# A change to a kernel

A Trainium2 kernel in raw Bass. Each change is traced through the code before it is run; then its result is given, and at the end why.

## The reference

~~~python
import numpy as np
import jax
import jax.numpy as jnp
def _softmax(x, axis=-1):
    return jax.nn.softmax(x, axis=axis)
def _gelu(x):
    return jax.nn.gelu(x, approximate=True)
def _silu(x):
    return jax.nn.silu(x)
def _sigmoid(x):
    return jax.nn.sigmoid(x)
def _layernorm(x, axis=-1, eps=1e-05):
    m = jnp.mean(x, axis=axis, keepdims=True)
    v = jnp.var(x, axis=axis, keepdims=True)
    return (x - m) / jnp.sqrt(v + eps)
def _scatter_add(tgt, idx, src, axis=0):
    return tgt.at[idx].add(src)
def _segment_sum(src, seg, n):
    return jax.ops.segment_sum(src, seg, n)
kernel_name = 'mk_adj_ffn_d1_adj_r2_06478b'
def setup_inputs(seed: int=0):
    np.random.seed(seed)
    _w = jnp.asarray
    def _rec_inputs():
        import jax
        import jax.numpy as jnp
        _gk = jax.random.key(seed)
        x = -0.0002928 + 1 * jax.random.normal(jax.random.fold_in(_gk, 1), (16, 512, 256), jnp.float32)
        _a = jax.random.bernoulli(jax.random.fold_in(_gk, 2), 0.03125, (16, 512, 512))
        _a = jnp.logical_or(_a, jnp.swapaxes(_a, -1, -2))
        _a = jnp.logical_or(_a, jnp.eye(512, dtype=bool))
        adj = _a.astype(jnp.int32)
        return (x, adj)
    x, adj = _rec_inputs()
    def _L0_gnn_setup():
        import jax, jax.numpy as jnp
        import numpy as np
        B, N, H, NH = (8, 512, 256, 8)
        DK = H // NH
        key = jax.random.key(seed)
        ks = jax.random.split(key, 6)
        x = jax.random.normal(ks[0], (B, N, H), dtype=jnp.float32)
        adj = jax.random.randint(ks[1], (B, N, N), 0, 2, dtype=jnp.int32)
        adj = jnp.maximum(adj, jnp.eye(N, dtype=jnp.int32)[None])
        s = 1.0 / np.sqrt(H)
        Wq = jax.random.normal(ks[2], (H, H), dtype=jnp.float32) * s
        Wk = jax.random.normal(ks[3], (H, H), dtype=jnp.float32) * s
        Wv = jax.random.normal(ks[4], (H, H), dtype=jnp.float32) * s
        Wg = jax.random.normal(ks[5], (H, 2 * H), dtype=jnp.float32) * (1.0 / np.sqrt(2 * H))
        bg = jnp.zeros((H,), dtype=jnp.float32)
        return {'x': x, 'adj': adj, 'Wq': Wq, 'Wk': Wk, 'Wv': Wv, 'Wg': Wg, 'bg': bg}
    _L0_gnn_all = _L0_gnn_setup()
    _L0_gnn_in = {k: v for k, v in _L0_gnn_all.items() if k in ('Wq', 'Wk', 'Wv', 'Wg', 'bg')}
    del _L0_gnn_all
    def _L0_ffn_setup():
        import jax, jax.numpy as jnp
        import numpy as np
        B, T, H = (2, 1024, 256)
        E, K, INTER = (8, 2, 512)
        key = jax.random.key(seed)
        ks = jax.random.split(key, 8)
        s_h = 1.0 / np.sqrt(H)
        s_i = 1.0 / np.sqrt(INTER)
        return {'x': jax.random.normal(ks[0], (B, T, H), dtype=jnp.float32), 'router_w': jax.random.normal(ks[1], (H, E), dtype=jnp.float32) * s_h, 'Wg': jax.random.normal(ks[2], (E, H, INTER), dtype=jnp.float32) * s_h, 'Wu': jax.random.normal(ks[3], (E, H, INTER), dtype=jnp.float32) * s_h, 'Wd': jax.random.normal(ks[4], (E, INTER, H), dtype=jnp.float32) * s_i, 'Sg': jax.random.normal(ks[5], (H, INTER), dtype=jnp.float32) * s_h, 'Su': jax.random.normal(ks[6], (H, INTER), dtype=jnp.float32) * s_h, 'Sd': jax.random.normal(ks[7], (INTER, H), dtype=jnp.float32) * s_i}
    _L0_ffn_all = _L0_ffn_setup()
    _L0_ffn_in = {k: v for k, v in _L0_ffn_all.items() if k in ('router_w', 'Wg', 'Wu', 'Wd', 'Sg', 'Su', 'Sd')}
    del _L0_ffn_all
    return {'x': x, 'adj': adj, 'L0_gnn_Wq': _L0_gnn_in['Wq'], 'L0_gnn_Wk': _L0_gnn_in['Wk'], 'L0_gnn_Wv': _L0_gnn_in['Wv'], 'L0_gnn_Wg': _L0_gnn_in['Wg'], 'L0_gnn_bg': _L0_gnn_in['bg'], 'L0_ffn_router_w': _L0_ffn_in['router_w'], 'L0_ffn_Wg': _L0_ffn_in['Wg'], 'L0_ffn_Wu': _L0_ffn_in['Wu'], 'L0_ffn_Wd': _L0_ffn_in['Wd'], 'L0_ffn_Sg': _L0_ffn_in['Sg'], 'L0_ffn_Su': _L0_ffn_in['Su'], 'L0_ffn_Sd': _L0_ffn_in['Sd']}
def reference(x, adj, L0_gnn_Wq, L0_gnn_Wk, L0_gnn_Wv, L0_gnn_Wg, L0_gnn_bg, L0_ffn_router_w, L0_ffn_Wg, L0_ffn_Wu, L0_ffn_Wd, L0_ffn_Sg, L0_ffn_Su, L0_ffn_Sd):
    import jax
    import jax.numpy as jnp
    def _L0_gnn_ref(x, adj, Wq, Wk, Wv, Wg, bg):
        import jax, jax.numpy as jnp
        import numpy as np
        B, N, H, NH = (8, 512, 256, 8)
        DK = H // NH
        b, n, h = x.shape
        q = (x @ Wq.T).reshape(b, n, NH, DK)
        k = (x @ Wk.T).reshape(b, n, NH, DK)
        v = (x @ Wv.T).reshape(b, n, NH, DK)
        scores = jnp.einsum('bqhd,bkhd->bhqk', q, k) / jnp.sqrt(jnp.float32(DK))
        mask = (adj != 0)[:, None, :, :]
        scores = jnp.where(mask, scores, -jnp.inf)
        attn = jax.nn.softmax(scores, axis=-1)
        c = jnp.einsum('bhqk,bkhd->bqhd', attn, v).reshape(b, n, h)
        gate = jax.nn.sigmoid(jnp.concatenate([c, x], axis=2) @ Wg.T + bg)
        return gate * x + (1.0 - gate) * c
    def _L0_ffn_ref(x, router_w, Wg, Wu, Wd, Sg, Su, Sd):
        import jax, jax.numpy as jnp
        import numpy as np
        B, T, H = (2, 1024, 256)
        E, K, INTER = (8, 2, 512)
        b, t, h = x.shape
        flat = x.reshape(b * t, h)
        n = flat.shape[0]
        full_scores = jax.nn.softmax(flat @ router_w, axis=-1)
        w, idx = jax.lax.top_k(full_scores, K)
        w = w / jnp.sum(w, axis=-1, keepdims=True)
        cw = jnp.zeros((n, E), dtype=flat.dtype).at[jnp.arange(n)[:, None], idx].add(w)
        g = jnp.einsum('nh,ehi->eni', flat, Wg)
        u = jnp.einsum('nh,ehi->eni', flat, Wu)
        y = jnp.einsum('eni,eih->enh', jax.nn.silu(g) * u, Wd)
        out = jnp.einsum('ne,enh->nh', cw, y)
        out = out + jax.nn.silu(flat @ Sg) * (flat @ Su) @ Sd
        return out.reshape(b, t, h)
    x = x + _L0_gnn_ref(_layernorm(x, axis=-1), adj, L0_gnn_Wq, L0_gnn_Wk, L0_gnn_Wv, L0_gnn_Wg, L0_gnn_bg)
    x = x + _L0_ffn_ref(_layernorm(x, axis=-1), L0_ffn_router_w, L0_ffn_Wg, L0_ffn_Wu, L0_ffn_Wd, L0_ffn_Sg, L0_ffn_Su, L0_ffn_Sd)
    return x
_drawn_inputs = setup_inputs
def setup_inputs(seed=0):
    import zlib
    import numpy as np
    out = dict(_drawn_inputs(seed))
    spreads = {'L0_gnn_bg': (0.0, 0.27)}
    factors = {}
    for name, (base, spread) in spreads.items():
        noise = np.random.default_rng([zlib.crc32(name.encode()), seed]).standard_normal(out[name].shape)
        drawn = base * np.exp(spread * noise) if base else spread * noise
        out[name] = jnp.asarray(drawn.astype(out[name].dtype))
    for name, factor in factors.items():
        out[name] = (out[name] * factor).astype(out[name].dtype)
    return out
~~~

## The kernel

This version passes the check below. Parts that the changes do not touch are left out, as marked.

~~~python
from collections import namedtuple
from contextlib import ExitStack
import concourse.bass as bass
from concourse import mybir
P = 128
F32 = mybir.dt.float32
F32R = mybir.dt.float32r
# ... lines 8 to 13 stand in the diff
LN_EPS = 1e-5
MASKED = -1e30
BLOCK = 512
XW = 256 + 4
UNIT_AT = {"L0": 0, "M0": 1, "Q1": 2, "K1": 4, "V0": 6, "V1": 8, "C0": 10, "C1": 11, "R0": 12, "Z0": 14, "Z1": 15, "Z2": 16,
           "Z3": 17, "P0": 18, "P1": 19, "Q0": 22, "K0": 24, "X0": 29, "X1": 30}
HALVES = "QKV"
ACT_AT = {"exp": 5}
DVE_AT = {"choose": 3, "mark": 4, "weigh": 6, "place": 14, "stat": 12, "var": 12, "bias0": 4, "bias1": 16, "gate": (17, 19),
          "x1": (18, 20), "stat2": (19, 21), "var2": 23}
# ... lines 24 to 37 left out
def seam(nb, slots, count, slot, step, prepare=None):
# ... lines 39 to 47 left out
    for n in range(count):
        for q in range(4):
            step(n, q)
            if 4 * n + q < len(groups):
# ... lines 52 to 58 stand in the diff
    DK = D // NH
    KF = D // P
    HPT = P // DK
    SCALE = float(DK) ** -0.5
# ... lines 63 to 68 left out
    RING = 8
    GRP = 4
    TB_ = 2 * GRP
    HALF = 2 * P
    POS = NH * NT
    if True:
        def sb(name, shape, dt=F32):
            return held.enter_context(nc.sbuf_tensor(name, shape, dt))
        def sem(name):
            return sems.enter_context(nc.semaphore(name))
        S = banks[0:2]
        T = banks[2:4]
        C = banks[4]
# ... lines 82 to 100 left out
        ct = [sb(f"ct{i}", [P, N]) for i in range(2)]
        nmax = sb("nmax", [P, RING])
# ... lines 103 to 105 left out
        ct_h = sb("ct_h", [P, KF, N], F32R)
        ct_l = sb("ct_l", [P, KF, N], F32R)
# ... lines 108 to 114 stand in the diff
        bgh = sb("bgh", [P, D], F32R)
        bg2 = sb("bg2", [P, D], F32R)
        pick2 = sb("pick2", [P, P], F32R)
        rw = sb("rw", [P, KF, E])
        rw_wide = sb("rw_wide", [P, KF, DK])
# ... lines 120 to 125 left out
        tok_i = sb("tok_i", [P, NT], I32)
# ... lines 127 to 132 left out
        mv2 = sb("mv2", [P, NT, 2])
# ... lines 134 to 136 left out
        rstd2 = sb("rstd2", [P, NT])
# ... lines 138 to 141 left out
        ef = sb("ef", [P, NT, 2])
# ... lines 143 to 160 left out
        g_full = sem("g_full")
# ... lines 162 to 178 left out
        s_xn2 = sem("s_xn2")
        s_st = sem("s_st")
        s_rt = sem("s_rt")
        s_el = sem("s_el")
        s_rt0 = sem("s_rt0")
# ... lines 184 to 189 stand in the diff
        RT_EF = RT_IX + 1
        RT_OH = RT_EF + 1
# ... lines 192 to 218 left out
        def has(b, name, att, pre, post):
            kind = name[0]
# ... lines 221 to 224 left out
        def unit(b, name):
            return (b + 1) * NU + ORDER.index(name)
# ... lines 227 to 234 left out
        def behind(b, p, lag, att):
            if p >= lag:
                return b, p - lag, att
            before = att if not isinstance(b, int) else 0 < b <= NB
# ... lines 239 to 241 left out
        def pieces(b, p):
            if b == NB and p == UNIT_AT["R0"]:
                return [u for u in PIECES[p] if u[0] != "R0"]
# ... lines 245 to 252 stand in the diff
            m, j = r // HPT, r % HPT
            for rows in part:
# ... lines 255 to 340 left out
        def tensor(pe):
# ... lines 342 to 346 left out
            def turn(out, src, kf):
                for i in range(NT):
                    last = pe.transpose(out[:, P * i:P * i + P], src[:, i, P * kf:P * kf + P], ident[:, :])
                return last
            def do_unit(b, par, name, piece, end):
# ... lines 352 to 366 left out
                if name[0] == "P":
                    pe.wait_ge(s_xn, B * NT + NT)
                    last = turn(o, xn, k)
                elif name[0] in "QK":
# ... lines 371 to 374 left out
                    xs = s if k == 0 else 1 - s
                    c0 = (D if name[0] == "K" else 0) + P * k
                    last = split(o[:, :], wqkv_h[:, piece, c0:c0 + P], wqkv_l[:, piece, c0:c0 + P],
                                 xt_h[xs][:, piece, :], xt_l[xs][:, piece, :], piece == 0, piece == KF - 1)
                elif name[0] == "V":
                    i = 2 * k + piece
                    for kf in range(KF):
                        last = split(o[:, D * piece:D * piece + D], xt_h[1 - s][:, kf, P * i:P * i + P],
                                     xt_l[1 - s][:, kf, P * i:P * i + P], wqkv_h[:, kf, 2 * D:],
                                     wqkv_l[:, kf, 2 * D:], kf == 0, kf == KF - 1)
                elif name[0] == "C":
                    pe.wait_ge(s_norm, A * 2 + 2)
                    last = turn(o, c_tok, k)
                elif name[0] == "Z":
# ... lines 389 to 395 left out
                    for kf in range(KF):
                        pe.wait_ge(g_free, unit(b, f"C{kf}") + 1)
                        last = split(o[:, 0:D], ct_h[:, kf, tok], ct_l[:, kf, tok],
                                     wg_h[:, kf, :], wg_l[:, kf, :], False, kf == KF - 1)
                elif name[0] == "X":
                    pe.wait_ge(s_xn2, A * NT + NT)
                    last = turn(o, xn2, k)
# ... lines 403 to 412 left out
                elif name[0] == "R":
# ... lines 414 to 419 left out
                    last = pe.matmul(oe, ones_b[:, :], msum[:, :].rearrange("p (o e) -> p o e", o=1)
# ... lines 421 to 423 left out
            def at(b, p):
# ... lines 425 to 436 left out
                if was:
# ... lines 438 to 441 left out
                    for kt in range(NT):
                        last = pe.transpose(T[ep % 2][:, P * kt:P * kt + P],
# ... lines 444 to 452 left out
                if was and ep % TB_ == 0:
# ... lines 454 to 459 left out
                    for kt in range(NT):
                        for j in range(GRP):
                            last = pe.matmul(C[DK * j:DK * j + DK, HALF * r:HALF * r + HALF],
# ... lines 463 to 466 left out
                if was and ep % 16 == 0:
                    g = ep // 16
                    pe.wait_ge(s_ct, eb * 2 + g + 1)
                    for i in range(NT):
                        last = pe.transpose(C[:, P * i:P * i + P], ct[g][:, P * i:P * i + P], ident[:, :])
# ... lines 472 to 560 left out
        def vector(dve):
# ... lines 562 to 567 left out
            def split_qkv():
                dve.wait_ge(s_set, 3)
                dve.tensor_tensor(wqkv_l[:, 0, :], zf[:, 0:3 * D], f32(wqkv_h[:, 0, :]), ALU.subtract).then_inc(s_lo, 1)
                dve.tensor_tensor(wqkv_l[:, 1, :], df[:, 0:3 * D], f32(wqkv_h[:, 1, :]), ALU.subtract).then_inc(s_lo, 1)
# ... lines 572 to 578 stand in the diff
                dve.tensor_copy(bgh[:, :], bgt[:, :]).then_inc(s_set, 1)
                dve.wait_ge(s_pick, 2)
                dve.tensor_copy(rw_wide[:, :, 0:E], rw[:, :, :]).then_inc(s_pick, 1)
                dve.wait_ge(s_set, 5)
                dve.tensor_tensor(wg_l[:, :, :], x1[:, :, :], f32(wg_h[:, :, :]), ALU.subtract).then_inc(s_lo, 1)
                dve.tensor_tensor(bg2[:, :], bgt[:, :], f32(bgh[:, :]), ALU.subtract).then_inc(s_lo, 1)
# ... lines 585 to 682 left out
            def mark(A):
# ... lines 684 to 686 left out
                dve.tensor_tensor(oh, ef[:, :, :].rearrange("p i (k o) -> p (i k) o", o=1)
                                  .to_broadcast([P, 2 * NT, E]),
                                  iota_e[:, :].rearrange("p (o e) -> p o e", o=1)
                                  .to_broadcast([P, 2 * NT, E]), ALU.is_equal).then_inc(s_rt, 1)
                dve.wait_ge(s_rt, rt + RT_OH)
                ohk = oh.rearrange("p (i k) e -> p i k e", k=2)
                dve.tensor_tensor(mb[:, :, :], ohk[:, :, 0, :], ohk[:, :, 1, :], ALU.add).then_inc(s_rt, 1)
                dve.tensor_tensor(dl[:, :], mx8[:, :, 1], mx8[:, :, 0], ALU.subtract).then_inc(s_rt, 1)
                dve.wait_ge(s_rt, rt + RT_MB)
                dve.tensor_reduce(msd[:, :], mb[:, :, :].rearrange("p i e -> p e i"), AX_X,
# ... lines 697 to 711 stand in the diff
                dve.wait_ge(g_full, unit(b, "R0") + 1)
                low(b, par, "R0")
                dve.tensor_tensor(msum[:, :], msum[:, :], msd[:, :], ALU.add).then_inc(s_rt, 1)
                dve.wait_ge(g_free, unit(b, "R0") + 1)
                oh = onehot[:, :, :].rearrange("p (i k) e -> p i k e", k=2)
                dve.tensor_tensor(pick[:, :, :, :], oh, posb[:, :, :].rearrange("p i (o e) -> p i o e", o=1)
                                  .to_broadcast([P, NT, 2, E]), ALU.mult).then_inc(s_rt, 1)
                dve.wait_ge(s_rt, rt + RT_PICK)
# ... lines 720 to 798 left out
        def pool(pool):
# ... lines 800 to 805 left out
            for m in (ident, ident_b):
                pool.affine_select(out=m[:, :], in_=m[:, :], compare_op=ALU.not_equal, fill=1.0, base=0,
                                   pattern=[[-1, P]], channel_multiplier=1).then_inc(s_const, 1)
            pool.affine_select(out=below[:, :], in_=below[:, :], compare_op=ALU.is_gt, fill=0.0, base=0,
                               pattern=[[1, P]], channel_multiplier=-1).then_inc(s_const, 1)
# ... lines 811 to 824 stand in the diff
                if p in SCATTER_AT and 2 <= b <= NB:
                    if att:
                        pool.wait_ge(s_full, b * POS + p)
                        pool.nop().then_inc(s_held_pool, 1)
# ... lines 829 to 839 left out
                if post and p in (POOL_AT["diff"], POOL_AT["x1"]):
                    pool.wait_ge(s_norm, A * 2 + 2)
                    pool.wait_ge(s_xp, A * 32 + 32)
                    if p == POOL_AT["diff"]:
                        pool.wait_ge(s_mix, A * 4)
                        pool.tensor_tensor(diff[:, :, :], xnp[:, :, :], c_tok[:, :, :],
                                           ALU.subtract).then_inc(s_d, 1)
                    else:
                        pool.wait_ge(s_st, A * 32)
                        pool.wait_ge(s_xn2, A * NT)
                        pool.tensor_tensor(x1[:, :, :], xp[:, :, :], c_tok[:, :, :],
                                           ALU.add).then_inc(s_d, 1)
                if post and p == POOL_AT["rstd2"]:
                    pool.wait_ge(s_stat2, A * (2 * NT + 1) + 2 * NT + 1)
# ... lines 854 to 864 stand in the diff
def ffn_phase(nc, sems, held, banks, att, w_dram, xt2_dram, x1_dram, xg_dram, out, ident, msum, s_scat, nb, slots,
              region, experts, inter):
    D = out.shape[1]
    TOKENS = nb * BLOCK
    KF = D // P
    MT = inter // P
    NT = BLOCK // P
    SH = nb
    HB = BLOCK // 2
# ... lines 874 to 884 left out
    assert SH % 2 == 0 and NR % 2 == 1 and NT % 2 == 0
    MAXB = TOKENS // BLOCK
    def is_half(r):
        return r in (5, 11, 16, 22, 27, 33) or r == NR - 1
    def tiles(n):
        return NT // 2 if n >= SH and is_half(n - SH) else NT
    def place_of(r):
        halves = sum(is_half(q) for q in range(r))
        return halves if is_half(r) else r - halves
# ... lines 894 to 900 stand in the diff
            return held.enter_context(nc.sbuf_tensor(name, shape, dt))
        def sem(name):
            return sems.enter_context(nc.semaphore(name))
        GB, UB, TB, OB = banks[0:2], banks[2:4], banks[4:6], banks[6:8]
        raw1 = sb("raw1", [P, WC])
        wh1, wl1 = (sb(name, [P, WC], F32R) for name in ("wh1", "wl1"))
        xh0, xl0 = (sb(name, [P, KF, BLOCK], F32R) for name in ("xh0", "xl0"))
        xb0 = sb("xb0", [P, NT, XW])
        xb1 = sb("xb1", [P, NT, XW])
# ... lines 910 to 916 left out
        xh, xl, xb, ah, al = [xh0, xh1], [xl0, xl1], [xb0, xb1], [ah0, ah1], [al0, al1]
        fones = sb("fones", [P, P], BF16)
        pad = sb("pad", [P, NT, XW])
        padi = sb("padi", [P, NT], I32)
# ... lines 921 to 929 left out
        ef = sb("eft", [P, experts])
# ... lines 931 to 961 left out
        htab_e = sb("htab_e", [P, NHALF], I32)
        htab_r = sb("htab_r", [P, NHALF], I32)
        tstart = sb("tstart", [P, experts])
        ends = sb("ends", [P, experts], I32)
        own = sb("own", [P, 1])
        wa = sb("wa", [P, NT])
        wb = sb("wb", [P, NT])
# ... lines 969 to 974 stand in the diff
        s_ones = sem("s_ones")
        s_k = sem("s_k")
        s_cnt = sem("s_cnt")
        s_tb = sem("s_tb")
        s_th = sem("s_th")
        s_pad = sem("s_pad")
        s_tail = sem("s_tail")
# ... lines 982 to 994 stand in the diff
        u_full = sem("u_full")
# ... lines 996 to 1001 left out
        s_held_dve, s_held_pool, s_held_sp = (sem(f"f_held_{e}") for e in ("dve", "pool", "sp"))
# ... lines 1003 to 1010 left out
        def flat(s):
            return xb[s][:, :, :].rearrange("p i w -> p (i w)")[:, 0:KF * BLOCK]
# ... lines 1013 to 1016 left out
        def pool(pool, scatter):
# ... lines 1018 to 1027 left out
            def add(n, s, first):
# ... lines 1029 to 1045 left out
        def sync(sp):
# ... lines 1047 to 1054 left out
            def load_weights(n, s):
                r = n - SH
                c = place_of(r)
                e = sp.value_load((htab_e if is_half(r) else tab_e)[0:1, c:c + 1], min_val=0, max_val=experts - 1)
                sp.dma_start(raw[s][:, :], w_dram[bass.ds(e, 1)].rearrange("o p c -> p (o c)")).then_inc(s_raw[s], 16)
            def load_routed(n, s):
                r, tl = n - SH, tiles(n)
# ... lines 1062 to 1069 stand in the diff
                for part in range(3):
                    c = slice(CH * part, CH * part + CH)
# ... lines 1072 to 1082 left out
            def load_expert(n):
                s = n % 2
                if n == SH - 1:
                    sp.wait_ge(s_tb, TB_N)
# ... lines 1087 to 1096 stand in the diff
                    sp.wait_ge(s_scat, nb * 2 * NT * 16)
                    sp.wait_ge(s_tail, experts * 16)
                    sp.wait_ge(s_pad, 32)
                load_routed(n + 1, 1 - s)
            def body(n):
                s, shared, before, after = flags(n)
                if before is None:
                    return
                if n + 1 == SH - 2:
                    sp.wait_ge(att.s_st, nb * 32)
                if after:
                    sp.wait_ge(x_lo, n * KF)
                    sp.nop().then_inc(s_held_sp, 1)
                    load_shared(n + 1, 1 - s)
                if SH - 2 <= n <= NBLK - 3:
                    load_expert(n + 1)
                if n == HALF_TABLES:
# ... lines 1114 to 1125 stand in the diff
                        sp.wait_ge(s_y[j], n)
                    sp.dma_start(run_of(out, n - 1), yb[1 - s][:, :, :]).then_inc(s_yb[1 - s], 16)
                    if after:
                        load_x1(n + 1, 1 - s)
            def end():
                for t in range(2):
# ... lines 1132 to 1147 stand in the diff
                return pe.matmul(out_, ll, rh, start=False, stop=last)
            def gate_up(n, s, m, shared):
                ws = wslot(s, shared)
                cols = P * tiles(n)
                if m == 0:
                    pe.wait_ge(x_lo, n * 2 + 2)
# ... lines 1154 to 1157 left out
                for w, (bank, free, full) in enumerate([(GB, s_sg, g_full), (UB, s_am, u_full)]):
# ... lines 1159 to 1162 left out
                    for k in range(KF):
                        c = CH * w + inter * k + P * m
                        last = split(bank[m % 2][:, 0:cols], wh[ws][:, c:c + P], wl[ws][:, c:c + P],
                                     xh[s][:, k, 0:cols], xl[s][:, k, 0:cols], k == 0, k == KF - 1)
                    last.then_inc(full, 1)
            def down(n, s, shared):
# ... lines 1169 to 1171 left out
                for j in range(2):
# ... lines 1173 to 1176 left out
                    for ii in range(tiles(n) // 2):
                        i = tiles(n) // 2 * j + ii
                        for m in range(MT):
                            c = 2 * CH + D * m
                            last = split(OB[j][:, D * ii:D * ii + D], ah[s][:, m, P * i:P * i + P],
                                         al[s][:, m, P * i:P * i + P], wh[ws][:, c:c + D], wl[ws][:, c:c + D],
                                         m == 0, m == MT - 1)
                    last.then_inc(y_full, 1)
            def count_tokens():
                pe.wait_ge(s_ones, 1)
                pe.wait_ge(att.s_rt, nb * att.RT)
                pe.wait_ge(att.g_free, att.unit(nb + 1, "R0") + 1)
                pe.matmul(TB[0][:, 0:experts], fones[:, :], msum[:, :], start=True, stop=True).then_inc(s_cnt, 1)
            def quarter(n, q):
                s, shared, before, after = flags(n)
                if n == COUNT and q == 0:
# ... lines 1193 to 1217 stand in the diff
                if first:
                    act.wait_ge(s_yb[s], SH // 2 * 16)
                else:
                    act.wait_ge(s_acc, acc(n - 1 - SH))
                for j in range(2):
                    act.wait_ge(y_full, n * 2 + j + 1)
                    for ii in range(tiles(n) // 2):
                        i = tiles(n) // 2 * j + ii
                        last = act.activation(yb[s][:, i, :], OB[j][:, D * ii:D * ii + D], ACT.Copy,
                                              scale=wt[n % RING][:, i:i + 1])
                    last.then_inc(s_y[j], 1)
            def silu(n, s, m):
                k0 = n * MT + m
                cols = P * tiles(n)
                act.wait_ge(g_full, k0 + 1)
                if not (isinstance(k0, int) and k0 < 2):
                    act.wait_ge(s_am, k0 - 1)
                act.activation(sg[m % 2][:, 0:cols], GB[m % 2][:, 0:cols], ACT.Silu).then_inc(s_sg, 1)
                act.wait_ge(s_am, k0 + 1)
                act.activation(ah[s][:, m, 0:cols], am[m % 2][:, 0:cols], ACT.Copy).then_inc(s_ah, 1)
            def prepare(p):
                if p == FIRST_HIGH:
                    high(0, 0, True)
            def quarter(n, q):
# ... lines 1242 to 1247 stand in the diff
                        out_(n - 1, 1 - s, n <= SH + 2)
                if n == NBLK - 1 and q == MT - 1:
                    out_(n, s, False)
            return prepare, quarter
        def vector(dve):
            step = [0]
            def chain(ins):
                step[0] += 1
                ins.then_inc(s_tb, 1)
# ... lines 1257 to 1262 left out
            def low(s, part, before):
                dve.wait_ge(s_wh, before + part + 1)
                c = slice(CH * part, CH * part + CH)
                dve.tensor_tensor(wl[s][:, c], raw[s][:, c], f32(wh[s][:, c]), ALU.subtract).then_inc(s_wl, 1)
            def high_routed(n, s, part):
                dve.wait_ge(s_raw[s], (n - SH - s) * 8 + 16)
                if not (isinstance(n, int) and n == SH):
                    if part < 2:
                        dve.wait_ge(u_full, (n - 1) * MT)
                    else:
                        dve.wait_ge(y_full, (n - 1) * 2)
# ... lines 1274 to 1285 stand in the diff
                dve.wait_ge(s_sg, k0 + 1)
                if not (isinstance(k0, int) and k0 < 2):
                    dve.wait_ge(s_al, k0 - 1)
                cols = P * tiles(n)
                dve.tensor_tensor(am[m % 2][:, 0:cols], sg[m % 2][:, 0:cols], UB[m % 2][:, 0:cols],
                                  ALU.mult).then_inc(s_am, 1)
                dve.wait_ge(s_ah, k0 + 1)
                dve.tensor_tensor(al[s][:, m, 0:cols], am[m % 2][:, 0:cols], f32(ah[s][:, m, 0:cols]),
                                  ALU.subtract).then_inc(s_al, 1)
            def out_shared(n, s):
                dve.wait_ge(s_x1b[s], (n - s) * 8 + 16)
                if not isinstance(n, int) or n >= 2:
                    dve.wait_ge(s_yb[s], (n - s) * 8)
                for j in range(2):
                    dve.wait_ge(y_full, n * 2 + j + 1)
                    dve.tensor_tensor(yb[s][:, 2 * j:2 * j + 2, :], OB[j][:, :].rearrange("p (i d) -> p i d", d=D),
                                      x1b[s][:, 2 * j:2 * j + 2, :], ALU.add).then_inc(s_y[j], 1)
            def take(n, s):
# ... lines 1304 to 1322 stand in the diff
                dve.memset(pad[:, :, :], 0.0).then_inc(s_k, 1)
                dve.memset(px[:, :], 0.0).then_inc(s_k, 1)
                dve.memset(pr[:, :], float(UNUSED)).then_inc(s_k, 1)
                dve.wait_ge(s_k, K0)
                dve.tensor_copy(kf_[:, :], ki[:, :]).then_inc(s_k, 1)
                dve.tensor_scalar(kh_[:, :], ki[:, :], float(HB), None, ALU.add).then_inc(s_k, 1)
                dve.tensor_copy(sf[:, :], si[:, :]).then_inc(s_k, 1)
# ... lines 1330 to 1336 stand in the diff
                dve.tensor_scalar(jr[:, :], jf[:, :], float(BLOCK), None, ALU.mult).then_inc(s_k, 1)
                dve.wait_ge(s_k, K1 + 2)
                dve.wait_ge(s_cnt, 1)
                chain(dve.tensor_copy(cnt[:, :], TB[0][:, 0:experts]))
                def count_over(limits, result):
                    chain(dve.tensor_tensor(cmp[:, :, :], over(cnt[:, :], [P, experts, MAXB], "p (e o) -> p e o"),
                                            over(limits[:, :], [P, experts, MAXB], "p (o k) -> p o k"), ALU.is_gt))
                    chain(dve.tensor_reduce(result[:, :], cmp[:, :, :], AX_X, ALU.add))
# ... lines 1345 to 1413 left out
            def prepare(p):
                if p in SHARED_AT:
                    part = SHARED_AT[p]
                    if part == 0:
                        dve.wait_ge(att.g_full, att.unit(nb - 1, "V1") + 1)
                        dve.wait_ge(att.s_xnst, nb * 16)
                    dve.wait_ge(s_raws[part], 16)
# ... lines 1421 to 1427 stand in the diff
                    dve.wait_ge(att.t_full, nb * slots)
                if q == 0 and after is False:
# ... lines 1430 to 1433 left out
                if q == 1:
# ... lines 1435 to 1440 left out
                        tables()
# ... lines 1442 to 1448 stand in the diff
                        low_routed(n + 1, 1 - s, 2)
# ... lines 1450 to 1453 left out
def f32(t):
    return t.bitcast(F32)
def program(nc, x, adj, wqkv, wgate, bg, router_w, w_all, out):
    nb, n, d = x.shape
    experts = router_w.shape[1]
    inter = w_all.shape[2] * P // (3 * d)
    tokens = nb * n
    region = tokens + BLOCK
    assert XW == d + 4 and n == BLOCK
# ... lines 1463 to 1482 stand in the diff
            block = held.enter_context(nc.Block())
# ... lines 1484 to 1553 left out
~~~

## The check

Each version is built for the chip and then run in the instruction-level simulator with its race detector on. The run must end, and the outputs must be finite and agree with the reference within bounds. A version can fail by a data race, a semaphore race, a deadlock, NaN or inf, wrong values, a read of memory that it has not written, or a refusal by the build. The simulator fills memory that was never written with NaN and refuses most reads of bytes that still belong to an earlier tile.

## Change 1, to the kernel above

~~~diff
--- before.py
+++ after.py
@@ -8,6 +8,7 @@
 BF16 = mybir.dt.bfloat16
 I32 = mybir.dt.int32
 U32 = mybir.dt.uint32
+U16 = mybir.dt.uint16
 ALU = mybir.AluOpType
 ACT = mybir.ActivationFunctionType
 AX_X = mybir.AxisListType.X
@@ -52,7 +53,7 @@
                 for b, p in groups[4 * n + q]:
                     slot(b, p)
 def attention_phase(nc, sems, held, banks, x, adj, wqkv, wgate, bg, router_w, xn_dram, x1_dram, xt2_dram, xg_dram,
-                    ident, msum, xn2, idx, s_scat, region):
+                    ident, msum, xn2, xs, idx, s_scat, region):
     NB, N, D = x.shape
     NT = N // P
     NH = 8
@@ -108,7 +109,7 @@
         z = sb("z", [P, NT, D])
         diff = sb("diff", [P, NT, D])
         x1 = sb("x1", [P, NT, D])
-        W0, W1, WE, WT = D, D + 1, D + 2, D + 3
+        xs_meta = f32(xs[:, :, D:XW])
         wg_h = sb("wg_h", [P, 2 * KF, D], F32R)
         wg_l = sb("wg_l", [P, 2 * KF, D], F32R)
         bgt = sb("bgt", [P, D])
@@ -184,6 +185,7 @@
         s_lo = sem("s_lo")
         s_half = sem("s_half")
         s_pick = sem("s_pick")
+        s_halves = sem("s_halves")
         s_held_pe, s_held_dve, s_held_pool, s_held_sp = (sem(f"s_held_{e}") for e in ("pe", "dve", "pool", "sp"))
         RT_MAX = NT
         RT_IX = RT_MAX + NT
@@ -245,8 +247,6 @@
             if b == NB and p == SEAM_RANKS:
                 return [("R0", 0, True)] + PIECES[p]
             return PIECES[p]
-        def f32(t):
-            return t.bitcast(F32)
         def first(b):
             return isinstance(b, int) and b == -1
         def send_head(eng, r, part=range(3)):
@@ -572,7 +572,7 @@
             def prepare():
                 dve.memset(msum[:, :], 0.0).then_inc(s_rt0, 1)
                 dve.wait_ge(s_const, 9)
-                dve.tensor_scalar(xn2[:, :, WT], tok_i[:, :], -float(N), None, ALU.add).then_inc(s_rt0, 1)
+                dve.tensor_scalar(xs_meta[:, :, 3], tok_i[:, :], -float(N), None, ALU.add).then_inc(s_rt0, 1)
                 dve.tensor_copy(iota_e[:, :], iota_i[:, :]).then_inc(s_rt0, 1)
                 dve.wait_ge(s_rt0, 3)
                 dve.tensor_scalar(start_e[:, :], iota_e[:, :], float(region), None, ALU.mult).then_inc(s_rt0, 1)
@@ -697,15 +697,15 @@
                                   ALU.add).then_inc(s_rt, 1)
             def weigh(A):
                 rt = A * RT
-                wv = xn2[:, :, W0:W1 + 1]
+                wv = xs_meta[:, :, 0:2]
                 dve.wait_ge(s_el, A + 1)
                 dve.wait_ge(s_scat, A * 16 * 2 * NT)
                 dve.tensor_scalar(ea[:, :], el[:, :], 1.0, None, ALU.add).then_inc(s_rt, 1)
                 dve.wait_ge(s_rt, rt + RT_EA)
                 dve.reciprocal(wv[:, :, 0], ea[:, :]).then_inc(s_rt, 1)
                 dve.wait_ge(s_rt, rt + RT_W0)
-                dve.tensor_copy(xn2[:, :, WE], ef[:, :, 0]).then_inc(s_rt, 1)
-                dve.tensor_scalar(xn2[:, :, WT], xn2[:, :, WT], float(N), None, ALU.add).then_inc(s_rt, 1)
+                dve.tensor_copy(xs_meta[:, :, 2], ef[:, :, 0]).then_inc(s_rt, 1)
+                dve.tensor_scalar(xs_meta[:, :, 3], xs_meta[:, :, 3], float(N), None, ALU.add).then_inc(s_rt, 1)
                 dve.tensor_tensor(wv[:, :, 1], el[:, :], wv[:, :, 0], ALU.mult).then_inc(s_rt, 1)
             def place(b, par):
                 rt = (b - 2) * RT
@@ -811,14 +811,17 @@
             pool.iota(iota_i[:, :], [[1, E]], base=0, channel_multiplier=0).then_inc(s_const, 1)
             pool.iota(tok_i[:, :], [[P, NT]], base=0, channel_multiplier=1).then_inc(s_const, 1)
             pool.wait_ge(s_half, 1)
+            xs_half = xs[:, :, :].bitcast(U16)
+            xn2_half = xn2[:, :, :].bitcast(U16).rearrange("p i (d h) -> p i d h", h=2)
             def scatter(A, j):
                 if j == 0:
                     pool.wait_ge(s_rt, A * RT + RT_IDX)
                     pool.nop().then_inc(s_held_pool, 1)
+                    pool.wait_ge(s_halves, A * 2 + 2)
                 i, k = j // 2, j % 2
                 pool.indirect_dma_start(
                     out=xg_dram, out_offset=bass.IndirectOffsetOnAxis(ap=idx[:, i, k:k + 1], axis=0),
-                    in_=xn2[:, i, :], in_offset=None).then_inc(s_scat, 16)
+                    in_=xs[:, i, :], in_offset=None).then_inc(s_scat, 16)
             def at(b, p):
                 par, att, pre, post = flags(b)
                 B, A = b + 1, b - 1
@@ -854,11 +857,18 @@
                     pool.tensor_tensor(rstd2[:, :], vr2[:, :], mhalf[:, :], ALU.pow).then_inc(s_rstd2, 1)
                 if post and p == POOL_AT["xn2"]:
                     pool.wait_ge(s_rstd2, A + 1)
+                    if A > 0:
+                        pool.wait_ge(g_full, unit(b - 1, "X1") + 1)
+                        pool.nop().then_inc(s_held_pool, 1)
+                        pool.wait_ge(s_halves, A * 2)
+                    for i in range(NT):
+                        pool.tensor_scalar(xn2[:, i, :], x1[:, i, :], mv2[:, i, 0:1], rstd2[:, i:i + 1],
+                                           ALU.subtract, ALU.mult).then_inc(s_xn2, 1)
                     pool.wait_ge(s_scat, A * 16 * 2 * NT)
                     pool.nop().then_inc(s_held_pool, 1)
-                    for i in range(NT):
-                        pool.tensor_scalar(xn2[:, i, 0:D], x1[:, i, :], mv2[:, i, 0:1], rstd2[:, i:i + 1],
-                                           ALU.subtract, ALU.mult).then_inc(s_xn2, 1)
+                    pool.wait_ge(s_xn2, A * NT + NT)
+                    for h in range(2):
+                        pool.tensor_copy(xs_half[:, :, D * h:D * h + D], xn2_half[:, :, :, 1 - h]).then_inc(s_halves, 1)
             return at, scatter
         return Attention(sync, tensor, scalar, vector, pool, unit, RT, s_done, t_free, t_full, pv, s_rt, g_full, g_free,
                          s_st, s_ref, s_xnst)
@@ -894,7 +904,7 @@
     def acc(r):
         return 16 * sum(tiles(SH + q) for q in range(r))
     assert sum(is_half(r) for r in range(NR)) == NHALF
-    W0, W1, WE, WT = D, D + 1, D + 2, D + 3
+    W0, W1, WE, WT = range(4)
     UNUSED = experts * region
     if True:
         def sb(name, shape, dt=F32):
@@ -969,6 +979,8 @@
         RING = 4
         wt = [sb(f"wt{i}", [P, NT]) for i in range(RING)]
         ix = [sb(f"ix{i}", [P, NT], U32) for i in range(RING)]
+        xt16 = [sb(f"xt16_{s}", [P, 2 * KF, BLOCK], U16) for s in range(2)]
+        xm = [sb(f"xm{s}", [P, NT, XW - D]) for s in range(2)]
         raw0 = sb("raw0", [P, WC])
         wh0, wl0 = (sb(name, [P, WC], F32R) for name in ("wh0", "wl0"))
         raw, wh, wl = [raw0, raw1], [wh0, wh1], [wl0, wl1]
@@ -982,13 +994,15 @@
         s_raws = [sem(f"s_raws{t}") for t in range(3)]
         s_raw = [sem(f"s_raw{s}") for s in range(2)]
         s_xb = [sem(f"s_xb{s}") for s in range(2)]
+        s_xt = [sem(f"s_xt{s}") for s in range(2)]
+        s_xm = [sem(f"s_xm{s}") for s in range(2)]
+        s_word = sem("s_word")
         s_x1b = [sem(f"s_x1b{s}") for s in range(2)]
         s_yb = [sem(f"s_yb{s}") for s in range(2)]
         s_acc = sem("s_acc")
         s_wh = sem("s_wh")
         s_wl = sem("s_wl")
         s_tk = sem("s_tk")
-        x_full = sem("x_full")
         x_hi = sem("x_hi")
         x_lo = sem("x_lo")
         g_full = sem("g_fullb")
@@ -1062,8 +1076,10 @@
                 c = place_of(r)
                 row = sp.value_load((htab_r if is_half(r) else tab_r)[0:1, c:c + 1], min_val=0,
                                     max_val=UNUSED + (HB if is_half(r) else 0))
-                sp.dma_start(xb[s][:, 0:tl, :], xg_dram[bass.ds(row, P * tl)].rearrange("(p i) d -> p i d", i=tl)
-                             ).then_inc(s_xb[s], 16)
+                tokens = xg_dram[bass.ds(row, P * tl)]
+                sp.dma_start_transpose(xt16[s][:, :, 0:P * tl], tokens.bitcast(U16)[:, 0:2 * D]).then_inc(s_xt[s], 16)
+                sp.dma_start(xm[s][:, 0:tl, :], f32(tokens)[:, D:XW].rearrange("(i p) c -> p i c", p=P)
+                             ).then_inc(s_xm[s], 16)
             def weights():
                 for h in range(len(att.s_ref)):
                     sp.wait_ge(att.s_ref[h], nb * 48)
@@ -1087,10 +1103,8 @@
                     sp.wait_ge(s_th, TH_N)
                 sp.wait_ge(s_wl, 3 if n <= SH else parts(n - 1, False) + 3)
                 load_weights(n + 1, 1 - s)
-                if n <= SH:
-                    sp.wait_ge(x_lo, n * KF)
-                else:
-                    sp.wait_ge(x_full, (n - SH) * KF)
+                if n > SH:
+                    sp.wait_ge(s_word, (n - SH) * 2)
                     sp.wait_ge(s_tk, (n - SH) * TK)
                 sp.nop().then_inc(s_held_sp, 1)
                 if n == SH - 1:
@@ -1114,12 +1128,12 @@
                     sp.wait_ge(s_tb, TB_N)
                     sp.dma_start(out[TOKENS:TOKENS + BLOCK].rearrange("(q p) d -> p q d", p=P),
                                  pad[:, :, 0:D]).then_inc(s_pad, 16)
-                    sp.dma_start(xg_dram[UNUSED:UNUSED + BLOCK].rearrange("(q p) d -> p q d", p=P),
+                    sp.dma_start(f32(xg_dram[UNUSED:UNUSED + BLOCK]).rearrange("(q p) d -> p q d", p=P),
                                  pad[:, :, :]).then_inc(s_pad, 16)
                 if HALF_TABLES <= n < HALF_TABLES + experts // 2:
                     for e in range(2 * (n - HALF_TABLES), 2 * (n - HALF_TABLES) + 2):
                         row = sp.value_load(ends[0:1, e:e + 1], min_val=0, max_val=(experts - 1) * region + TOKENS)
-                        sp.dma_start(xg_dram[bass.ds(row, BLOCK)].rearrange("(p q) d -> p q d", q=NT),
+                        sp.dma_start(f32(xg_dram[bass.ds(row, BLOCK)]).rearrange("(p q) d -> p q d", q=NT),
                                      pad[:, :, :]).then_inc(s_tail, 16)
                 if before:
                     for j in range(2):
@@ -1132,16 +1146,6 @@
                     sp.wait_ge(s_yb[t], SH // 2 * 16)
             return weights, first, second, body, end
         def tensor(pe):
-            def turn(n, s):
-                pe.wait_ge(s_xb[s], (n - s) * 8 + 16)
-                for k in range(KF):
-                    if n > SH:
-                        pe.wait_ge(x_lo, n * 2 + k - 1)
-                    elif k == 0:
-                        pe.wait_ge(s_tb, 1)
-                    for i in range(tiles(n)):
-                        last = pe.transpose(TB[k][:, P * i:P * i + P], xb[s][:, i, P * k:P * k + P], ident[:, :])
-                    last.then_inc(x_full, 1)
             def split(out_, lh, ll, rh, rl, first, last):
                 pe.matmul(out_, lh, rh, start=first, stop=False)
                 pe.matmul(out_, lh, rl, start=False, stop=False)
@@ -1193,25 +1197,30 @@
                     count_tokens()
                 gate_up(n, s, q, shared)
                 if q == 1:
-                    if after is False:
-                        turn(n + 1, 1 - s)
                     if before is not None:
                         down(n - 1, 1 - s, before)
                 if n == NBLK - 1 and q == MT - 1:
                     down(n, s, False)
             return quarter
         def scalar(act):
+            def words(n, s):
+                tl = P * tiles(n)
+                act.wait_ge(s_xt[s], (n - SH - s) * 8 + 16)
+                act.wait_ge(x_lo, (n - 1) * KF)
+                halves = flat(s).bitcast(U16).rearrange("p (k t h) -> p k t h", k=KF, h=2)
+                for h in range(2):
+                    act.activation(halves[:, :, 0:tl, 1 - h], xt16[s][:, KF * h:KF * h + KF, 0:tl],
+                                   ACT.Copy).then_inc(s_word, 1)
             def high(n, s, shared):
                 if shared:
                     act.wait_ge(s_xb[s], (n - s) * 8 + 16)
-                    if not isinstance(n, int) or n >= 2:
-                        act.wait_ge(u_full, (n - 1) * MT)
+                else:
+                    act.wait_ge(s_word, (n - SH) * 2 + 2)
+                if n >= 2:
+                    act.wait_ge(u_full, (n - 1) * MT)
+                cols = P * tiles(n)
                 for k in range(KF):
-                    if not shared:
-                        act.wait_ge(x_full, (n - SH) * 2 + k + 1)
-                    cols = P * tiles(n)
-                    act.activation(xh[s][:, k, 0:cols],
-                                   flat(s)[:, BLOCK * k:BLOCK * k + BLOCK] if shared else TB[k][:, 0:cols],
+                    act.activation(xh[s][:, k, 0:cols], flat(s)[:, BLOCK * k:BLOCK * k + cols],
                                    ACT.Copy).then_inc(x_hi, 1)
             def out_(n, s, first):
                 act.wait_ge(s_tk, (n - SH) * TK + TK)
@@ -1242,6 +1251,8 @@
                 s, shared, before, after = flags(n)
                 silu(n, s, q)
                 if q == 1:
+                    if after is False:
+                        words(n + 1, 1 - s)
                     if after is not None:
                         high(n + 1, 1 - s, after)
                     if before is False:
@@ -1274,12 +1285,11 @@
                 high(s, part)
             def low_routed(n, s, part):
                 low(s, part, parts(n, False))
-            def low_x(n, s, shared):
+            def low_x(n, s):
                 for k in range(KF):
                     dve.wait_ge(x_hi, n * 2 + k + 1)
                     cols = P * tiles(n)
-                    dve.tensor_tensor(xl[s][:, k, 0:cols], flat(s)[:, BLOCK * k:BLOCK * k + BLOCK] if shared else
-                                      TB[k][:, 0:cols], f32(xh[s][:, k, 0:cols]), ALU.subtract).then_inc(x_lo, 1)
+                    dve.tensor_tensor(xl[s][:, k, 0:cols], flat(s)[:, BLOCK * k:BLOCK * k + cols], f32(xh[s][:, k, 0:cols]), ALU.subtract).then_inc(x_lo, 1)
             def mul(n, s, m):
                 k0 = n * MT + m
                 dve.wait_ge(u_full, k0 + 1)
@@ -1304,19 +1314,19 @@
                 r, tl = n - SH, tiles(n)
                 t0 = r * TK
                 c = place_of(r)
-                dve.wait_ge(s_xb[s], (n - s) * 8 + 16)
+                dve.wait_ge(s_xm[s], (n - SH - s) * 8 + 16)
                 if n >= SH + RING:
                     dve.wait_ge(s_acc, acc(r - RING + 1))
                 if n > SH:
                     dve.wait_ge(s_tk, t0)
                 dve.nop().then_inc(s_held_dve, 1)
                 dve.tensor_copy(own[:, :], (hef if is_half(r) else tef)[:, c:c + 1]).then_inc(s_tk, 1)
-                dve.tensor_copy(ix[n % RING][:, 0:tl], xb[s][:, 0:tl, WT]).then_inc(s_tk, 1)
+                dve.tensor_copy(ix[n % RING][:, 0:tl], xm[s][:, 0:tl, WT]).then_inc(s_tk, 1)
                 dve.wait_ge(s_tk, t0 + 2)
-                dve.scalar_tensor_tensor(out=wa[:, 0:tl], in0=xb[s][:, 0:tl, WE], scalar=own[:, 0:1],
-                                         in1=xb[s][:, 0:tl, W0], op0=ALU.is_equal, op1=ALU.mult).then_inc(s_tk, 1)
-                dve.scalar_tensor_tensor(out=wb[:, 0:tl], in0=xb[s][:, 0:tl, WE], scalar=own[:, 0:1],
-                                         in1=xb[s][:, 0:tl, W1], op0=ALU.not_equal, op1=ALU.mult).then_inc(s_tk, 1)
+                dve.scalar_tensor_tensor(out=wa[:, 0:tl], in0=xm[s][:, 0:tl, WE], scalar=own[:, 0:1],
+                                         in1=xm[s][:, 0:tl, W0], op0=ALU.is_equal, op1=ALU.mult).then_inc(s_tk, 1)
+                dve.scalar_tensor_tensor(out=wb[:, 0:tl], in0=xm[s][:, 0:tl, WE], scalar=own[:, 0:1],
+                                         in1=xm[s][:, 0:tl, W1], op0=ALU.not_equal, op1=ALU.mult).then_inc(s_tk, 1)
                 dve.wait_ge(s_tk, t0 + 4)
                 dve.tensor_tensor(wt[n % RING][:, 0:tl], wa[:, 0:tl], wb[:, 0:tl], ALU.add).then_inc(s_tk, 1)
             def count_blocks():
@@ -1330,7 +1340,7 @@
                 dve.tensor_copy(of[:, :, :], oi[:, :, :]).then_inc(s_k, 1)
                 dve.tensor_copy(ef[:, :], ei[:, :]).then_inc(s_k, 1)
                 dve.tensor_copy(jf[:, :], ji[:, :]).then_inc(s_k, 1)
-                dve.tensor_copy(pad[:, :, WT], padi[:, :]).then_inc(s_k, 1)
+                dve.tensor_copy(pad[:, :, D + WT], padi[:, :]).then_inc(s_k, 1)
                 dve.memset(ones_e[:, :], 1.0).then_inc(s_k, 1)
                 dve.wait_ge(s_k, K1)
                 dve.tensor_scalar(est[:, :], ef[:, :], float(region), None, ALU.mult).then_inc(s_k, 1)
@@ -1421,7 +1431,7 @@
                     high(SW, part)
                     low(SW, part, 0)
                 if p == FIRST_LOW:
-                    low_x(0, 0, True)
+                    low_x(0, 0)
             def quarter(n, q):
                 s, shared, before, after = flags(n)
                 if n == 0 and q == 0:
@@ -1442,7 +1452,7 @@
                     if n == HALF_TABLES:
                         half_tables()
                     if after is not None:
-                        low_x(n + 1, 1 - s, after)
+                        low_x(n + 1, 1 - s)
                     if after is False:
                         take(n + 1, 1 - s)
                         high_routed(n + 1, 1 - s, 2)
@@ -1463,20 +1473,21 @@
     xn_dram = nc.dram_tensor("xn_dram", (tokens, d), F32, kind="Internal").ap()
     x1_dram = nc.dram_tensor("x1_dram", (tokens, d), F32, kind="Internal").ap()
     xt2_dram = nc.dram_tensor("xt2_dram", (nb, P, n * d // P), F32, kind="Internal").ap()
-    xg_dram = nc.dram_tensor("xg_dram", (experts * region + BLOCK, XW), F32, kind="Internal").ap()
+    xg_dram = nc.dram_tensor("xg_dram", (experts * region + BLOCK, XW), I32, kind="Internal").ap()
     with ExitStack() as ctx:
         def sb(name, shape, dt=F32):
             return ctx.enter_context(nc.sbuf_tensor(name, shape, dt))
         ident = sb("ident", [P, P])
         msum = sb("msum", [P, experts], BF16)
-        xn2 = sb("xn2", [P, n // P, XW])
+        xn2 = sb("xn2", [P, n // P, d])
+        xs = sb("xs", [P, n // P, XW], I32)
         idx = sb("idx", [P, n // P, 2], U32)
         banks = [ctx.enter_context(nc.psum_tensor(f"bank{i}", [P, 512], F32)) for i in range(8)]
         s_scat = ctx.enter_context(nc.semaphore("s_scat"))
         slots = 8 * (n // P)
         with ExitStack() as held:
             att = attention_phase(nc, ctx, held, banks, x, adj, wqkv, wgate, bg, router_w, xn_dram, x1_dram, xt2_dram,
-                                  xg_dram, ident, msum, xn2, idx, s_scat, region)
+                                  xg_dram, ident, msum, xn2, xs, idx, s_scat, region)
         with ExitStack() as held:
             ffn = ffn_phase(nc, ctx, held, banks, att, w_all, xt2_dram, x1_dram, xg_dram, out, ident, msum, s_scat, nb,
                             slots, region, experts, inter)
~~~

### Trace

1. Hunks in order.
 - `U16` is added. Attention takes `xs`. `W0..WT` become `xs_meta = f32(xs[:, :, D:XW])`. `s_halves` is added and the local `f32` goes.
 - `prepare` and `weigh` write the meta words into `xs`. Pool `scatter` sends `xs` rows after `s_halves`. The Pool `xn2` step gains the waits on `X1` and `s_halves` and two `tensor_copy` splits.
 - FFN: `W0..WT = range(4)`, new `xt16`, `xm`, `s_xt`, `s_xm`, `s_word`; `x_full` and PE `turn` go.
 - `load_routed` becomes a DMA transpose plus a meta load. `load_expert` trades its `x_lo`/`x_full` waits for `s_word`.
 - ACT gains `words`; `high` and `low_x` read `flat(s)`; `take` reads `xm`.
 - `xg_dram` becomes I32, `xn2` narrows to 256 words, `xs` is [P,4,260] I32.

2. Names. The `f32` in `xs_meta` resolves to the module-level `def f32(t)`. `do_unit` assigns its own `xs = s if k == 0 else 1 - s`, a local of that function, so Pool's closure still sees the parameter. `A > 0` needs a Python integer; the same Pool function already evaluates `2 <= b <= NB`. In the FFN, `tiles(n)` compares `n >= SH` on every block, so `n >= 2` is equally legal. Whether left-out lines still name `x_full` or the old columns is not visible.

3. Layout of a row. `xs_half` is 520 halfwords wide. For h=0, halfwords 0..255 receive `xn2_half[..., 1]`, the high halves; for h=1, 256..511 receive the low halves. Meta words 256..259 are halfwords 512..519, so nothing overlaps. In `words`, the transpose of `[:, 0:2 * D]` gives 512 columns as four groups of 128. Groups 0,1 (h=0) go to `halves[..., 1]` and groups 2,3 to `halves[..., 0]`. Within each pair, group c (0 or 1) at partition p is feature 128c+p, which is what `xh[s][:, k, :]` needs. The words come back intact.

4. Does a copy of uint16 alter bits? The Vector page says integers are exact below 2^24 in fp32. ScalarE also computes in fp32 internally, and 65535 fits. Equal dtypes in and out leave the integers whole. Pool's copy meets the same bound.

5. Token order. The old load used `(p i)`; the transpose puts row t in column t, so tile i partition p holds row 128i+p. The meta load uses `(i p) c -> p i c`, the same row. `down` takes `P * i:P * i + P`, and `wt[..][:, i]`, `ix` agree. A half block has tl=2: 256 rows, columns 0:256, groups still 4, `xm[:, 0:2]`. The readers cut at `cols` and `tl`, so no unwritten column is read.

6. Pool `xn2`, A=0 (b=1): no X1 wait; four `tensor_scalar` bring `s_xn2` to 4; `s_scat` >= 0; `s_xn2` >= 4 orders the copies after the writes; `s_halves` becomes 2. A=1: `g_full >= unit(1,"X1")+1` means PE has finished its transposes of the old `xn2`; `s_halves` >= 2 means both old copies have read it; `s_scat` >= 128 = 16*8 means the scatters of A=0 have read `xs`. A=15: `s_scat` >= 1920, `s_halves` >= 30. These waits cover the Pool warning that consecutive instructions are no barrier.

7. Can those waits lock? X1 of b-1 sits at slot 30 of the previous block and needs that block's `s_xn2`, now signalled before the scatter wait. The `s_scat` wait was in this slot already, and the scatters it counts precede it on Pool. In `scatter`, `s_halves >= A*2+2` is met by a step issued in an earlier block. No cycle shows.

8. Meta. `weigh` waits `s_scat` at A*128 before writing `xs_meta`, and the scatter waits `s_rt` up to RT_IDX, past the weigh writes as before. Column 3 starts at `tok_i - N` in `prepare`. Every word of the row is therefore written: features by step 6, meta here.

9. `xg_dram`. Pad writes go through `f32(xg_dram...)`, dtypes matching, so no cast on SP, which the DMA page would forbid. Zero features are zero halves. `pad[:, :, D + WT]` is word 259, which `xm` reads as column 3. The first routed load waits `s_scat`, `s_tail` and `s_pad` at n = SH-1 = 15, so all DRAM rows have landed.

10. `xt16`/`xm` reuse. `load_expert(15)` loads 16 into slot 0 and `load_expert(16)` loads 17 into slot 1; neither has an earlier reader. `load_expert(17)` loads 18 into slot 0 after `s_word` >= 2 (words(16) done) and `s_tk` >= TK (take(16) done). At general n the thresholds are those of block n-1, the slot's last user. The removed `x_lo` wait guarded `xb`, which routed DMAs no longer write.

11. `words(16, 0)`: `s_xt[0]` >= 16 and `x_lo` >= 30, meaning low_x(14), the last reader of `xb[0]`, has finished. `words(18, 0)`: `s_xt[0]` >= 32, `x_lo` >= 34. Then `high` waits `s_word` 2 then 6, so the same-engine read after write is held. `u_full >= (n-1)*MT` frees `xh[s]` from block n-2. `low_x` starts from `x_hi`, which follows all of that.

12. Does `words` starve? words(n+1) runs in block n, quarter 1. Its DMA is issued in `body(n-1)`, needing words(n-1) and take(n-1), both of block n-2. Its `x_lo` comes from low_x(n) in block n-1. Forward progress holds.

13. Removed `turn`. Its waits on `s_tb` protected `TB[0]` after `count_tokens`; no printed later write to TB remains. `gate_up` still waits `x_lo`.

14. The transpose itself. It is on SP (HWDGE), 2-byte, 512 or 256 rows, destination SBUF, no accumulate. All printed transposes come from SP, so the two-stream corruption does not arise. The 32-byte rule needs an aligned `xt16`, which follows small tensors such as `own` [P, 1]; the allocator's padding is not printed. The dynamic source offset and the 3-D output are left to the builder; the Trainium skill does not say.

15. Space and overlay. Growth is about 8 KiB for `xt16`, 128 B for `xm`, about 4 KiB for `xs`; the total cannot be formed. The printed large FFN tensors stay well under 208 KiB. `xt16` pushes `raw0`, `wh0`, `wl0` upward. The first write to `xt16` follows the `s_scat` wait on SP.

16. Weighing: no certain fault was found. The riskiest new access is the dynamic DMA transpose into `xt16`, whose reuse is closed by `sp.wait_ge(s_word, (n - SH) * 2)`. What remains is a build refusal over alignment or the transpose's form, and next an overlay race with attention buffers. A pass is the forecast.

Verdict before the run: it passes the check (chance of passing: 73 in 100).

### Result

The version passed the check. It also gave the right result on a Trainium2 chip.

## Why change 1 passed

A near version produced NaN or inf:

~~~text
NonfiniteError: xs has 40 nan elements, 0.1201923076923077%
~~~

From that version to this one (the hunks that bear on the fault; 5 others are left out):

~~~diff
--- before.py
+++ after.py
@@ -110,5 +110,5 @@
         diff = sb("diff", [P, NT, D])
         x1 = sb("x1", [P, NT, D])
-        W0, W1, WE, WT = D, D + 1, D + 2, D + 3
+        xs_meta = f32(xs[:, :, D:XW])
         wg_h = sb("wg_h", [P, 2 * KF, D], F32R)
         wg_l = sb("wg_l", [P, 2 * KF, D], F32R)
@@ -1081,5 +1079,5 @@
                 tokens = xg_dram[bass.ds(row, P * tl)]
                 sp.dma_start_transpose(xt16[s][:, :, 0:P * tl], tokens.bitcast(U16)[:, 0:2 * D]).then_inc(s_xt[s], 16)
-                sp.dma_start(xm[s][:, 0:tl, :], tokens[:, D:XW].rearrange("(i p) c -> p i c", p=P)
+                sp.dma_start(xm[s][:, 0:tl, :], f32(tokens)[:, D:XW].rearrange("(i p) c -> p i c", p=P)
                              ).then_inc(s_xm[s], 16)
             def weights():
@@ -1476,5 +1474,5 @@
     x1_dram = nc.dram_tensor("x1_dram", (tokens, d), F32, kind="Internal").ap()
     xt2_dram = nc.dram_tensor("xt2_dram", (nb, P, n * d // P), F32, kind="Internal").ap()
-    xg_dram = nc.dram_tensor("xg_dram", (experts * region + BLOCK, XW), F32, kind="Internal").ap()
+    xg_dram = nc.dram_tensor("xg_dram", (experts * region + BLOCK, XW), I32, kind="Internal").ap()
     with ExitStack() as ctx:
         def sb(name, shape, dt=F32):
@@ -1483,5 +1481,5 @@
         msum = sb("msum", [P, experts], BF16)
         xn2 = sb("xn2", [P, n // P, d])
-        xs = sb("xs", [P, n // P, XW])
+        xs = sb("xs", [P, n // P, XW], I32)
         idx = sb("idx", [P, n // P, 2], U32)
         banks = [ctx.enter_context(nc.psum_tensor(f"bank{i}", [P, 512], F32)) for i in range(8)]
~~~

The place most likely to break is the repacked row. `pool.tensor_copy(xs_half[:, :, D * h:D * h + D], ...)` puts two halfwords of different features in each 32-bit word. Words 128 to 255 of `xs` pair low mantissa halves, so their bits are arbitrary, and some have the all-ones exponent of an fp32 NaN.

The near version declared `xs` and `xg_dram` as F32. Its message, "xs has 40 nan elements, 0.1201923076923077%", gives 40 / 0.001201923 = 33,280 = 128 × 260, the size of one `xs[:, i, :]`. The read is therefore likely the scatter's `in_=xs[:, i, :]`. The message does not name the instruction.

This version declares `xs = sb("xs", [P, n // P, XW], I32)` and `xg_dram` as I32. Packed words then travel as integers. Of a packed row only the four metadata words are seen as floats, through `xs_meta = f32(xs[:, :, D:XW])` and `f32(tokens)[:, D:XW]`; the pad writes view whole rows of `xg_dram` as floats, but their feature words are zeros. The bytes are the same; that the float-typed `xs`, read with NaN patterns in it, was refused comes from the message. The row is rebuilt exactly: halves 0 and 1 go to `halves[..., 1]` and `halves[..., 0]`, and uint16 values are below 2^24, so fp32 arithmetic would keep them in both engines that copy them, Pool and ScalarE. The near version on a chip: not run.

The trace in hindsight. The forecast was right, but no step asked what the words mean as fp32: step 1 noted `xg_dram` becomes I32 and `xs` is I32 without a reason. Step 3, which shows the repack to be exact, and steps 6, 10 and 11, which close reuse, carried the pass.

Step 12 is false where it says "Its `x_lo` comes from low_x(n) in block n-1": `words(n+1)` waits `x_lo` >= n*KF, satisfied through low_x(n-1), run in block n-2. Progress still holds.

Step 14's doubt about alignment and step 15's about space and overlay rested on unprinted allocation; step 14's doubt about the transpose's form rested on what the builder accepts, which is not printed either. The pass settles the build; the given chip result agrees on that run.

To carry over. When a change packs halves of floats into 32-bit words, check the dtype of the view through which each instruction or DMA reads them, which is the declared dtype only where the read takes no bitcast: an integer view keeps bit patterns from being taken for NaN, with a float view only for words that are real floats.
